# A change to a kernel

A Trainium2 kernel in Tile for eight cores. Each change is traced through the code before it is run; then its result is given, and at the end why.

## The inputs

The reference program's inputs, by name, type and shape, before any split over the cores:

~~~text
x: bfloat16 [128, 128, 512]
adj: bfloat16 [128, 128, 128]
L0_gnn_W: bfloat16 [8, 512, 64]
L0_gnn_b: bfloat16 [8, 64]
L0_gnn_a_self: bfloat16 [8, 64]
L0_gnn_a_neigh: bfloat16 [8, 64]
L1_gnn_W1: bfloat16 [1024, 512]
L1_gnn_b1: bfloat16 [1024]
L1_gnn_gamma: bfloat16 [1024]
L1_gnn_beta: bfloat16 [1024]
L1_gnn_W2: bfloat16 [512, 1024]
L1_gnn_b2: bfloat16 [512]
~~~

## The kernel

This version passes the check below.

~~~python
from concourse import mybir
import concourse.bass as bass
from concourse.libnrt import PhysicalAddress, get_dma_mask_from_physical, logical_to_physical_core_id
BF = mybir.dt.bfloat16
F32 = mybir.dt.float32
A = mybir.AluOpType
ACT = mybir.ActivationFunctionType
ET = mybir.EngineType
NB = 16
G = 2
NG = NB // G
RG = [list(range(8))]
def input_shard_spec():
    ax = ("core_a", "core_b", "hbm")
    return {"x": (ax, None, None), "adj": (ax, None, None)}
def kernel(tc, ins, outs):
    nc = tc.nc
    x, adj = ins["x"], ins["adj"]
    W, b0 = ins["L0_gnn_W"], ins["L0_gnn_b"]
    a_s, a_n = ins["L0_gnn_a_self"], ins["L0_gnn_a_neigh"]
    W1, b1 = ins["L1_gnn_W1"], ins["L1_gnn_b1"]
    gam, bet = ins["L1_gnn_gamma"], ins["L1_gnn_beta"]
    W2, b2 = ins["L1_gnn_W2"], ins["L1_gnn_b2"]
    out = outs[0]
    V, S, P_, T, SP = nc.vector, nc.scalar, nc.gpsimd, nc.tensor, nc.sync
    def bc(ap, shape):
        return ap.to_broadcast(shape)
    with (
        tc.tile_pool(name="const", bufs=1) as cp,
        tc.tile_pool(name="work", bufs=2) as wp,
        tc.tile_pool(name="ptp", bufs=2, space=bass.MemoryType.PSUM) as ptp,
        tc.tile_pool(name="pmm", bufs=2, space=bass.MemoryType.PSUM) as pmm,
        tc.tile_pool(name="pacc", bufs=1, space=bass.MemoryType.PSUM) as pacc,
        tc.tile_pool(name="php", bufs=2, space=bass.MemoryType.PSUM) as php,
        tc.tile_pool(name="dram", bufs=1, space=bass.MemoryType.DRAM) as dp,
    ):
        xs = [cp.tile([128, G, 512], BF, name=f"x{g}") for g in range(NG)]
        Wsb = cp.tile([128, 4, 512], BF, name="Wsb")
        W1n = cp.tile([128, 8, 512], BF, name="W1n")
        W2n = cp.tile([128, 4, 1024], BF, name="W2n")
        asn = cp.tile([128, 2, 512], BF, name="asn")
        b0B = cp.tile([128, 512], BF, name="b0B")
        b2B = cp.tile([128, 512], BF, name="b2B")
        An = cp.tile([128, NB, 128], BF, name="An")
        wB = cp.tile([128, NB, 128], BF, name="wB")
        cvec = cp.tile([24, 128], BF, name="cvec")
        xv = x.rearrange("(g n) c d -> g c n d", n=G)
        SP.dma_start(xs[0][:], xv[0])
        for k in range(4):
            S.dma_start(
                Wsb[:, k, :].rearrange("p (h u) -> p h u", u=64),
                W[:, k * 128:(k + 1) * 128, :].rearrange("h p u -> p h u"),
            )
        SP.dma_start(asn[:, 0, :], a_s.rearrange("h u -> (h u)").partition_broadcast(128))
        SP.dma_start(asn[:, 1, :], a_n.rearrange("h u -> (h u)").partition_broadcast(128))
        SP.dma_start(xs[1][:], xv[1])
        SP.dma_start(An[:], adj.rearrange("n c e -> c n e"))
        S.dma_start(wB[:], adj[:, 0, :].partition_broadcast(128))
        for g in range(2, NG):
            SP.dma_start(xs[g][:], xv[g])
        S.dma_start(cvec[0:8, :], b1.rearrange("(k p) -> k p", p=128))
        S.dma_start(cvec[8:16, :], gam.rearrange("(k p) -> k p", p=128))
        S.dma_start(cvec[16:24, :], bet.rearrange("(k p) -> k p", p=128))
        SP.dma_start(W1n[:], W1.rearrange("(a p) d -> p a d", p=128))
        SP.dma_start(W2n[:], W2.rearrange("(a p) h -> p a h", p=128))
        S.dma_start(b0B[:], b0.rearrange("h u -> (h u)").partition_broadcast(128))
        S.dma_start(b2B[:], b2[:].partition_broadcast(128))
        ident = cp.tile([128, 128], BF, name="ident")
        identf = cp.tile([128, 128], F32, name="identf")
        V.memset(identf[:], 0.0)
        P_.affine_select(out=identf[:], in_=identf[:], compare_op=A.not_equal, fill=1.0, base=0,
                         pattern=[[-1, 128]], channel_multiplier=1)
        V.tensor_copy(out=ident[:], in_=identf[:])
        ones1 = cp.tile([128, 1], BF, name="ones1")
        V.memset(ones1[:], 1.0)
        epsc = cp.tile([128, 1], F32, name="epsc")
        V.memset(epsc[:], 1e-5)
        hTs = []
        for i in range(2):
            h_ = cp.tile([128, 8, G, 130], BF, name=f"hT{i}")
            V.memset(h_[:, :, :, 128:130], 1.0)
            hTs.append(h_)
        Wa = cp.tile([128, 4, 16], BF, name="Wa")
        waf = cp.tile([128, 2, 4, 8], F32, name="waf")
        for t in range(2):
            tmp = wp.tile([128, 4, 512], BF, name="watmp")
            V.tensor_tensor(out=tmp[:], in0=Wsb[:], in1=bc(asn[:, t, :].unsqueeze(1), [128, 4, 512]), op=A.mult)
            V.tensor_reduce(out=waf[:, t], in_=tmp[:].rearrange("p k (h u) -> p k h u", u=64),
                            axis=mybir.AxisListType.X, op=A.add)
            V.tensor_copy(out=Wa[:, :, t * 8:(t + 1) * 8], in_=waf[:, t])
        ccol = cp.tile([128, 24], F32, name="ccol")
        gbT = cp.tile([128, 8, 2], BF, name="gbT")
        pc = ptp.tile([128, 24], BF, name="tp")
        T.transpose(pc[:], cvec[:], ident[0:24, 0:24])
        V.tensor_copy(out=ccol[:], in_=pc[:])
        V.tensor_copy(out=gbT[:, :, 0], in_=ccol[:, 16:24])
        V.tensor_scalar(out=gbT[:, :, 1], in0=ccol[:, 8:16], scalar1=-1.0 / 1024, scalar2=None, op0=A.mult)
        xTs = [cp.tile([128, 4, G, 128], BF, name=f"xT{g}") for g in range(NG)]
        sc = cp.tile([128, NB, 16], F32, name="sc")
        E8 = cp.tile([128, NB, 8, 2], BF, name="E8")
        E2 = cp.tile([128, NB, 8], BF, name="E2")
        Fb = [cp.tile([128, 4, 8, 128], BF, name=f"F{q}") for q in range(4)]
        for q in range(4):
            for gg in range(2):
                g = 2 * q + gg
                for n in range(G):
                    pt = ptp.tile([128, 4, 128], BF, name="tp")
                    for k in range(4):
                        T.transpose(pt[:, k, :], xs[g][:, n, k * 128:(k + 1) * 128], ident[:])
                    S.copy(out=xTs[g][:, :, n, :], in_=pt[:])
            ps = ptp.tile([128, 4, 16], F32, name="tp")
            for j in range(4):
                g, n = 2 * q + j // 2, j % 2
                for k in range(4):
                    T.matmul(ps[:, j, :], lhsT=xTs[g][:, k, n, :], rhs=Wa[:, k, :], start=k == 0, stop=k == 3)
            ns = slice(4 * q, 4 * q + 4)
            V.tensor_copy(out=sc[:, ns, :], in_=ps[:])
            S.activation(out=E8[:, ns], in_=bc(sc[:, ns, 8:16].unsqueeze(3), [128, 4, 8, 2]), func=ACT.Exp, scale=0.8)
            S.activation(out=E2[:, ns, :], in_=sc[:, ns, 8:16], func=ACT.Exp, scale=0.2)
            scs = wp.tile([128, 4, 8], F32, name="scs")
            V.tensor_copy(out=scs[:], in_=sc[:, ns, 0:8])
            pst = ptp.tile([32, 128], F32, name="tp")
            T.transpose(pst[:], scs[:].rearrange("p a b -> p (a b)"), identf[:])
            Fr = wp.tile([32, 128], BF, name="Fr")
            S.activation(out=Fr[:], in_=pst[:], func=ACT.Exp, scale=-0.8)
            fd = dp.tile([32, 128], BF, name=f"fd{q}")
            SP.dma_start(fd[:], Fr[:])
            SP.dma_start(Fb[q][:].rearrange("p a h i -> p (a h i)"),
                         fd[:].rearrange("a i -> (a i)").partition_broadcast(128))
        H = cp.tile([128, NB, 128], BF, name="H")
        V.tensor_scalar(out=H[:], in0=An[:], scalar1=0.0, scalar2=None, op0=A.not_equal)
        V.tensor_tensor(out=An[:], in0=H[:], in1=wB[:], op=A.mult)
        degw = cp.tile([128, NB], F32, name="degw")
        V.tensor_reduce(out=degw[:], in_=An[:], axis=mybir.AxisListType.X, op=A.add)
        def guarded_recip(dst, src):
            msk = wp.tile([128, NB], F32, name="msk")
            V.tensor_scalar(out=msk[:], in0=src, scalar1=0.0, scalar2=None, op0=A.is_gt)
            V.tensor_scalar(out=dst, in0=src, scalar1=1e-30, scalar2=None, op0=A.max)
            V.reciprocal(out=dst, in_=dst)
            V.tensor_tensor(out=dst, in0=dst, in1=msk[:], op=A.mult)
        Dn = cp.tile([128, NB], F32, name="Dn")
        guarded_recip(Dn[:], degw[:])
        pb = ptp.tile([128, NB], F32, name="tp")
        for n in range(NB):
            T.matmul(pb[:, n:n + 1], lhsT=H[:, n, :], rhs=ones1[:], start=True, stop=True)
        Bd = cp.tile([128, NB], F32, name="Bd")
        V.tensor_copy(out=Bd[:], in_=pb[:])
        Be = cp.tile([128, NB], F32, name="Be")
        guarded_recip(Be[:], Bd[:])
        HT = cp.tile([128, NB, 128], BF, name="HT")
        GT = cp.tile([128, NB, 128], BF, name="GT")
        for q in range(4):
            ns = slice(4 * q, 4 * q + 4)
            dg = wp.tile([128, 4, 128], BF, name="dg")
            U = wp.tile([128, 4, 128], BF, name="U")
            for j in range(4):
                P_.tensor_scalar(out=dg[:, j, :], in0=ident[:], scalar1=Dn[:, 4 * q + j:4 * q + j + 1], scalar2=None, op0=A.mult)
            p1 = ptp.tile([128, 4, 128], F32, name="tp")
            for j in range(4):
                T.matmul(p1[:, j, :], lhsT=H[:, 4 * q + j, :], rhs=ident[:], start=True, stop=True)
            S.copy(out=HT[:, ns, :], in_=p1[:])
            p2 = ptp.tile([128, 4, 128], F32, name="tp")
            for j in range(4):
                T.matmul(p2[:, j, :], lhsT=H[:, 4 * q + j, :], rhs=dg[:, j, :], start=True, stop=True)
            V.tensor_tensor(out=U[:], in0=p2[:], in1=bc(Be[:, ns].unsqueeze(2), [128, 4, 128]), op=A.mult)
            p3 = ptp.tile([128, 4, 128], F32, name="tp")
            for j in range(4):
                T.matmul(p3[:, j, :], lhsT=HT[:, 4 * q + j, :], rhs=U[:, j, :], start=True, stop=True)
            S.copy(out=GT[:, ns, :], in_=p3[:])
        W1T = cp.tile([128, 4, 1024], BF, name="W1T")
        for hb in range(8):
            pt = ptp.tile([128, 4, 128], BF, name="tp")
            for k in range(4):
                T.transpose(pt[:, k, :], W1n[:, hb, k * 128:(k + 1) * 128], ident[:])
            S.copy(out=W1T[:, :, hb * 128:(hb + 1) * 128], in_=pt[:])
        W2T = cp.tile([128, 8, 512], BF, name="W2T")
        for hb in range(8):
            pt = ptp.tile([128, 4, 128], BF, name="tp")
            for ob in range(4):
                T.transpose(pt[:, ob, :], W2n[:, ob, hb * 128:(hb + 1) * 128], ident[:])
            V.tensor_copy(out=W2T[:, hb, :], in_=pt[:].rearrange("p a b -> p (a b)"))
        pv = ptp.tile([128, 4, 2], F32, name="tp")
        for ob in range(4):
            for hb in range(8):
                T.matmul(pv[:, ob, :], lhsT=W2T[:, hb, ob * 128:(ob + 1) * 128], rhs=gbT[:, hb, :], start=hb == 0, stop=hb == 7)
        vc = cp.tile([128, 2, 4], F32, name="vc")
        V.tensor_copy(out=vc[:].rearrange("p a b -> p b a"), in_=pv[:])
        pvt = ptp.tile([8, 128], F32, name="tp")
        T.transpose(pvt[:], vc[:].rearrange("p a b -> p (a b)"), identf[:])
        vrow = cp.tile([8, 128], BF, name="vrow")
        V.tensor_copy(out=vrow[:], in_=pvt[:])
        vd = dp.tile([8, 128], BF, name="vd")
        vB = cp.tile([128, 2, 512], BF, name="vB")
        S.dma_start(vd[:], vrow[:])
        S.dma_start(vB[:].rearrange("p a o -> p (a o)"), vd[:].rearrange("a o -> (a o)").partition_broadcast(128))
        for hb in range(8):
            V.scalar_tensor_tensor(out=W2T[:, hb, :], in0=W2T[:, hb, :], scalar=ccol[:, 8 + hb:9 + hb],
                                   in1=vB[:, 1, :], op0=A.mult, op1=A.add)
        V.tensor_scalar(out=vB[:, 0, :], in0=vB[:, 0, :], scalar1=0.5, scalar2=None, op0=A.mult)
        V.tensor_scalar(out=b2B[:], in0=b2B[:], scalar1=0.5, scalar2=None, op0=A.mult)
        rdeg = cp.tile([128, NB], F32, name="rdeg")
        V.tensor_reduce(out=rdeg[:], in_=H[:], axis=mybir.AxisListType.X, op=A.add)
        G1 = cp.tile([128, NB], F32, name="G1")
        V.tensor_tensor(out=G1[:], in0=rdeg[:], in1=Dn[:], op=A.mult)
        stages = [dp.tile([8, G * 128 * 512], BF, name=f"stage{g}") for g in range(NG)]
        def rstd_of(dst, var):
            S.activation(out=dst, in_=var, func=ACT.Ln, bias=epsc[:])
            S.activation(out=dst, in_=dst, func=ACT.Exp, scale=-0.5)
        ys, ybs, GyTs = {}, {}, {}
        def attention(g, n):
            b = g * G + n
            if n == 0:
                GyTs[g] = wp.tile([128, 4, G, 128], BF, name="GyT")
            pf = pmm.tile([128, 512], F32, name="mm")
            for k in range(4):
                T.matmul(pf[:], lhsT=xTs[g][:, k, n, :], rhs=Wsb[:, k, :], start=k == 0, stop=k == 3)
            fe = wp.tile([128, 8, 66], BF, name="fe")
            P_.tensor_copy(out=fe[:, :, 64], in_=E2[:, b, :])
            V.tensor_tensor(out=fe[:, :, 0:64], in0=pf[:].rearrange("p (h u) -> p h u", u=64),
                            in1=bc(E2[:, b, :].unsqueeze(2), [128, 8, 64]), op=A.mult)
            Pm = wp.tile([128, 8, 128], BF, name="Pm")
            V.tensor_tensor(out=Pm[:].rearrange("p h (i t) -> p h i t", t=2),
                            in0=Fb[b // 4][:, b % 4].rearrange("p h (i t) -> p h i t", t=2),
                            in1=bc(E8[:, b].unsqueeze(2), [128, 8, 64, 2]), op=A.max)
            Pq = wp.tile([128, 8, 128], BF, name="Pq")
            V.tensor_tensor(out=Pq[:], in0=Pm[:], in1=bc(HT[:, b, :].unsqueeze(1), [128, 8, 128]), op=A.mult)
            acc = pacc.tile([128, 2, 512], F32, name="acc")
            for h in range(8):
                T.matmul(acc[:, h // 4, (h % 4) * 65:(h % 4) * 65 + 65], lhsT=Pq[:, h, :], rhs=fe[:, h, 0:65], start=True, stop=True)
            av = acc[:, :, 0:260].rearrange("p a (h u) -> p a h u", u=65)
            r = wp.tile([128, 2, 4], F32, name="r")
            V.reciprocal(out=r[:], in_=av[:, :, :, 64])
            t = wp.tile([128, 512], BF, name="t")
            V.tensor_tensor(out=t[:].rearrange("p (a h u) -> p a h u", a=2, h=4), in0=av[:, :, :, 0:64],
                            in1=bc(r[:].unsqueeze(3), [128, 2, 4, 64]), op=A.mult)
            tb = wp.tile([128, 512], BF, name="tb")
            P_.tensor_tensor(out=tb[:], in0=t[:], in1=b0B[:], op=A.add)
            z1 = wp.tile([128, 512], BF, name="z1")
            V.scalar_tensor_tensor(out=z1[:], in0=tb[:], scalar=0.0, in1=xs[g][:, n, :], op0=A.max, op1=A.add)
            st = wp.tile([128, 6], F32, name="st")
            mv = wp.tile([128, 2], F32, name="mv")
            rs = wp.tile([128, 1], F32, name="rs")
            V.bn_stats(out=st[:], in_=z1[:])
            V.bn_aggr(out=mv[:], in_=st[:])
            rstd_of(rs[:], mv[:, 1:2])
            y = wp.tile([128, 512], BF, name="y", bufs=3)
            V.tensor_scalar(out=y[:], in0=z1[:], scalar1=mv[:, 0:1], scalar2=rs[:], op0=A.subtract, op1=A.mult)
            rn = wp.tile([128, 512], BF, name="rn")
            P_.tensor_scalar(out=rn[:], in0=vB[:, 0, :], scalar1=G1[:, b:b + 1], scalar2=None, op0=A.mult)
            rn2 = wp.tile([128, 512], BF, name="rn2")
            P_.tensor_tensor(out=rn2[:], in0=rn[:], in1=b2B[:], op=A.add)
            yb = wp.tile([128, 512], BF, name="yb", bufs=2 * G + 2)
            P_.tensor_tensor(out=yb[:], in0=y[:], in1=rn2[:], op=A.add)
            ybs[b] = yb
            pg = ptp.tile([128, 4, 128], F32, name="tp")
            for k in range(4):
                T.matmul(pg[:, k, :], lhsT=y[:, k * 128:(k + 1) * 128], rhs=GT[:, b, :], start=True, stop=True)
            S.copy(out=GyTs[g][:, :, n, :], in_=pg[:])
        def hidden(g, hbs):
            hT, gy = hTs[g % 2], GyTs[g]
            for hb in hbs:
                ph = php.tile([128, G * 128], F32, name="hp")
                for k in range(4):
                    T.matmul(ph[:], lhsT=W1T[:, k, hb * 128:(hb + 1) * 128], rhs=gy[:, k].rearrange("p n c -> p (n c)"),
                             start=k == 0, stop=k == 3)
                S.activation(out=hT[:, hb, :, 0:128], in_=ph[:].rearrange("p (n c) -> p n c", c=128), func=ACT.Relu,
                             bias=ccol[:, hb:hb + 1])
        def second(g, n, ot):
            b = g * G + n
            hT = hTs[g % 2]
            pz = pmm.tile([128, 512], F32, name="mm")
            gr = ptp.tile([128, 129], F32, name="tp")
            for hb in range(8):
                T.matmul(gr[:], lhsT=hT[:, hb, n, 0:128], rhs=hT[:, hb, n, 0:129], start=hb == 0, stop=hb == 7)
                T.matmul(pz[:], lhsT=hT[:, hb, n, 0:128], rhs=W2T[:, hb, :], start=hb == 0, stop=hb == 7)
            junk = wp.tile([128, 128], BF, name="junk")
            ss = wp.tile([128, 4], F32, name="ss")
            V.scalar_tensor_tensor(out=junk[:], in0=gr[:, 0:128], scalar=1.0 / 1024, in1=ident[:], op0=A.mult, op1=A.mult,
                                   accum_out=ss[:, 0:1])
            V.tensor_scalar(out=ss[:, 1:2], in0=gr[:, 128:129], scalar1=1.0 / 1024, scalar2=None, op0=A.mult)
            V.scalar_tensor_tensor(out=ss[:, 2:3], in0=ss[:, 1:2], scalar=ss[:, 1:2], in1=ss[:, 0:1], op0=A.mult, op1=A.subtract)
            V.tensor_scalar(out=ss[:, 2:3], in0=ss[:, 2:3], scalar1=-1.0, scalar2=0.0, op0=A.mult, op1=A.max)
            rstd_of(ss[:, 3:4], ss[:, 2:3])
            z = wp.tile([128, 512], BF, name="z")
            S.activation(out=z[:], in_=pz[:], func=ACT.Identity, scale=ss[:, 3:4])
            pq = pmm.tile([128, 512], F32, name="mm")
            T.matmul(pq[:], lhsT=GT[:, b, :], rhs=z[:], start=True, stop=True)
            q = wp.tile([128, 512], BF, name="q")
            V.scalar_tensor_tensor(out=q[:], in0=ybs[b][:], scalar=2.0, in1=pq[:], op0=A.mult, op1=A.add)
            st = wp.tile([128, 6], F32, name="st2")
            mv = wp.tile([128, 2], F32, name="mv2")
            rs = wp.tile([128, 1], F32, name="rs2")
            V.bn_stats(out=st[:], in_=q[:])
            V.bn_aggr(out=mv[:], in_=st[:])
            rstd_of(rs[:], mv[:, 1:2])
            V.tensor_scalar(out=ot[:, n, :], in0=q[:], scalar1=mv[:, 0:1], scalar2=rs[:], op0=A.subtract, op1=A.mult)
        ov = out.rearrange("(r g n) c d -> g r c n d", g=NG, n=G)
        with tc.collective(replica_groups=RG, shared_outs=[s[:] for s in stages], sems=NG) as cc:
            for n in range(G):
                attention(0, n)
            for g in range(NG):
                ot = wp.tile([128, G, 512], BF, name="ot", bufs=3)
                for n in range(G):
                    hidden(g, range(n * 4, n * 4 + 4))
                    if g + 1 < NG:
                        attention(g + 1, n)
                for n in range(G):
                    second(g, n, ot)
                SP.dma_start(ov[g, 0], ot[:])
                for arm in tc.SwitchCoreId([ET.Pool, ET.SP], n=128):
                    me = arm.logical % 8
                    root = logical_to_physical_core_id(arm.logical - me, arm.node_id_4, trn_type="TRN2")
                    if me == 0:
                        if g == 0:
                            cc.wait_entry_barrier(synchronizes=[s[:] for s in stages])
                        inc = 0
                        for r in range(1, 8):
                            src = logical_to_physical_core_id(arm.logical + r, arm.node_id_4, trn_type="TRN2")
                            inc += bin(get_dma_mask_from_physical(src, root)).count("1")
                        cc.wait_inc(cc.sems[g], inc, acquire=[stages[g][:]])
                        for r in range(1, 8):
                            SP.dma_start(ov[g, r].rearrange("c n d -> n c d"),
                                         stages[g][r].rearrange("(n c d) -> n c d", n=G, c=128))
                    else:
                        pa = PhysicalAddress.from_phys(root, node_id=arm.node_id_4)
                        cc.remote_dma(stages[g][me].rearrange("(n c d) -> c n d", n=G, c=128), ot[:],
                                      remote_sem=cc.sems[g], pid=pa.pnc, routing_id=pa.rid,
                                      dma_engine_mask=get_dma_mask_from_physical(arm.pa.phys, root))
~~~

## The check

Each version is built for the chip and then run in the instruction-level simulator with its race detector on. The run must end, and the outputs must be finite and agree with the reference within bounds. A version can fail by a data race, a semaphore race, a deadlock, NaN or inf, wrong values, a read of memory that it has not written, or a refusal by the build. The simulator fills memory that was never written with NaN and refuses most reads of bytes that still belong to an earlier tile. Tile gives a tile its slot at its first write; tiles of one tag take their slots in the order in which the code first writes them, while other ready work may be reordered; a deadlock over slots is found when the kernel is built.

## Change 1, to the kernel above

~~~diff
--- before.py
+++ after.py
@@ -204,8 +204,7 @@
         V.tensor_tensor(out=G1[:], in0=rdeg[:], in1=Dn[:], op=A.mult)
         stages = [dp.tile([8, G * 128 * 512], BF, name=f"stage{g}") for g in range(NG)]
         def rstd_of(dst, var):
-            S.activation(out=dst, in_=var, func=ACT.Ln, bias=epsc[:])
-            S.activation(out=dst, in_=dst, func=ACT.Exp, scale=-0.5)
+            P_.tensor_scalar(out=dst, in0=var, scalar1=1e-5, scalar2=-0.5, op0=A.add, op1=A.pow)
         ys, ybs, GyTs = {}, {}, {}
         def attention(g, n):
             b = g * G + n
@@ -246,7 +245,7 @@
             y = wp.tile([128, 512], BF, name="y", bufs=3)
             V.tensor_scalar(out=y[:], in0=z1[:], scalar1=mv[:, 0:1], scalar2=rs[:], op0=A.subtract, op1=A.mult)
             rn = wp.tile([128, 512], BF, name="rn")
-            P_.tensor_scalar(out=rn[:], in0=vB[:, 0, :], scalar1=G1[:, b:b + 1], scalar2=None, op0=A.mult)
+            S.activation(out=rn[:], in_=vB[:, 0, :], func=ACT.Identity, scale=G1[:, b:b + 1])
             rn2 = wp.tile([128, 512], BF, name="rn2")
             P_.tensor_tensor(out=rn2[:], in0=rn[:], in1=b2B[:], op=A.add)
             yb = wp.tile([128, 512], BF, name="yb", bufs=2 * G + 2)
~~~

### Trace

1. The diff, hunk by hunk.
   - Hunk 1: `rstd_of` loses two ScalarE activations (Ln with `bias=epsc[:]`, then Exp with scale -0.5) and gains one GpSimd `tensor_scalar` with `op0=A.add`, scalar 1e-5, and `op1=A.pow`, scalar -0.5. It touches `rs`, `mv[:, 1:2]`, `ss[:, 2:4]` and `rs2`, all F32 in SBUF, and orphans `epsc`.
   - Hunk 2: `rn` moves from GpSimd `tensor_scalar` to ScalarE `activation` Identity with `scale=G1[:, b:b + 1]`. It touches `vB[:, 0, :]` (BF, 512 columns), `G1` (F32) and tag `rn`.

2. Algebra of hunk 1. Old: exp(-0.5·ln(var + 1e-5)). New: (var + 1e-5)^(-0.5). These are the same function. For var = 1 both give about 0.999995; for var = 0 both give about 316.2. Is the base ever negative? `mv[:, 1:2]` is a variance from `bn_aggr`, and `ss[:, 2:3]` passes through `op0=A.mult, op1=A.max` with 0.0, so it is at least 0. The base is at least 1e-5, up to rounding of a variance. No NaN arises from pow there.

3. Are the operands legal on GpSimd? The Trainium skill's PSUM page says GpSimd cannot touch PSUM. The three calls are `rstd_of(rs[:], mv[:, 1:2])`, `rstd_of(ss[:, 3:4], ss[:, 2:3])` and the second `rs`/`mv` pair. `rs`, `mv` and `ss` all come from `wp`, an SBUF pool; `gr`, which is in PSUM, is read only by VectorE. Shapes are [128,1] in and out, with immediate scalars. GpSimd already runs `tensor_scalar` here with a pointer scalar (`dg`). Pow as the second ALU operation on this engine is new; the Trainium skill does not say whether GpSimd has pow. No printed line refuses it, and `A.pow` would have to be an enum member, as with the other ALU operations.

4. Ordering of the new producer. For `rs`: VectorE writes `mv` through `bn_aggr`, GpSimd reads it and writes `rs`, then VectorE reads `rs` as `scalar2` for `y`. Tile follows RAW per tile across engines and emits the semaphores. For `ss`: columns 0..2 are written by VectorE, column 3 by GpSimd, and `S.activation(out=z[:], in_=pz[:], ..., scale=ss[:, 3:4])` reads column 3. That ScalarE read was a same-engine dependency before; now it crosses engines and Tile covers it likewise. In-place Exp on `dst` is gone, so one write remains.

5. Can GpSimd's queue order deadlock? In `attention`, GpSimd's code order is `fe` column 64, `tb`, rstd, `rn2`, `yb`. The rstd waits for VectorE's `z1` and statistics, which wait for `tb`, earlier in the queue. `rn2` waits for ScalarE's `rn`, which needs only `vB` and `G1`. `yb` waits for `y`, which needs the rstd, also earlier. No cycle. In `second`, rstd waits for VectorE results from `gr`, and VectorE waits on PE only. For g = 0, n = 0, then g = 3, and g = 7 with no `attention`, the same order holds. `SwitchCoreId([ET.Pool, ET.SP])` puts GpSimd work for the remote send after `second`; `ot` needs the last `rs2`, issued before that block, so the send waits on finished work rather than on anything behind it.

6. Slots. `rn` keeps bufs=2 and the same first-write order; its writer is now ScalarE and its reader `rn2` on GpSimd. For b = 2, slot 0 waits for `rn2` of b = 0, which depends on nothing later. Tags `rs`, `rs2`, `ss` are unchanged, and no space grows.

7. Values of `rn`. Identity gives func(scale·in + bias) per partition: vB[:, 0]·G1[b], the same product. Both engines compute in FP32 and round to BF. `vB[:, 0, :]` is halved by VectorE, and `G1` is written, before the first `attention`. A [128,1] F32 scale pointer is already used for `z`. The default bias is the one `z` uses with Identity, so no new constant is introduced.

8. Leftover `epsc`: it is written by `V.memset(epsc[:], 1e-5)` and never read. A tile with a writer and no reader is still released after that write. `Exp` remains in the setup loops, and its scores are untouched.

9. Weighing. No race, cycle, space or value fault follows from the code. The riskiest new access is the GpSimd pow writing `ss[:, 3:4]`, read by ScalarE as `scale`; it is closed by the SBUF allocation `ss = wp.tile([128, 4], F32, name="ss")` and Tile's dependency on that tile. The residual doubt is whether the build takes pow on GpSimd. The forecast is a pass.

Verdict before the run: it passes the check (chance of passing: 85 in 100).

### Result

The version was refused by the build.

~~~text
AssertionError: tensor_scalar on nc.gpsimd: op0=add and op1=pow must each be one of bypass, add, subtract, mult, max, min, is_equal, is_gt, is_ge, is_le, is_lt, the Pool engine's TENSOR_SCALAR op set (neuron-cc: NCC_IXCG966 "Instruction engine check failed (Pool)"; a bit-vector op pair is a Vector-engine-only form there, NCC_IBIR766). not_equal and the bit-vector ops run on nc.vector.tensor_scalar; divide, pow, mod and abs_max on neither engine's tensor_scalar
~~~

## Why change 1 failed

Another version passed the same check. Against the failing version:

~~~diff
--- before.py
+++ after.py
@@ -204,7 +204,8 @@
         V.tensor_tensor(out=G1[:], in0=rdeg[:], in1=Dn[:], op=A.mult)
         stages = [dp.tile([8, G * 128 * 512], BF, name=f"stage{g}") for g in range(NG)]
         def rstd_of(dst, var):
-            P_.tensor_scalar(out=dst, in0=var, scalar1=1e-5, scalar2=-0.5, op0=A.add, op1=A.pow)
+            S.activation(out=dst, in_=var, func=ACT.Sqrt, bias=epsc[:])
+            V.reciprocal(out=dst, in_=dst)
         ys, ybs, GyTs = {}, {}, {}
         def attention(g, n):
             b = g * G + n
~~~

The build stops at the single new line in `rstd_of`: `P_.tensor_scalar(out=dst, in0=var, scalar1=1e-5, scalar2=-0.5, op0=A.add, op1=A.pow)`. `P_` is `nc.gpsimd`. The message lists the operations that the Pool engine's `tensor_scalar` takes: bypass, add, subtract, mult, max, min, is_equal, is_gt, is_ge, is_le and is_lt. `op0=A.add` is in that list and `op1=A.pow` is not, so the assertion fires. The first `rstd_of` that the code writes is `rstd_of(rs[:], mv[:, 1:2])` in `attention(0, 0)`; the message does not say which call raised it, and any of them would.

The deciding rule comes from the message, which adds that pow runs on neither engine's `tensor_scalar`.

The passing version replaces the line by `S.activation(out=dst, in_=var, func=ACT.Sqrt, bias=epsc[:])` and `V.reciprocal(out=dst, in_=dst)`. That cures the fault: no pow is left, and 1/sqrt(var + 1e-5) is the same function. It uses the two operations that the ScalarE page advises in place of Rsqrt, in the other order: the page puts VectorE's reciprocal first and the Sqrt after it. The original kernel formed the same value with `ACT.Ln` and `ACT.Exp`, so it never asked for pow.

On a chip. The build refuses this version, so no program exists and nothing reaches a chip.

The trace in hindsight. Step 3 went wrong. It noted that pow "on this engine is new", wrote that "the Trainium skill does not say whether GpSimd has pow", and closed with "No printed line refuses it". The false move was to let the absence of a refusal, and a place in `mybir.AluOpType`, stand for acceptance by GpSimd's `tensor_scalar`.

The printed code gave a hint, not proof. The passing kernel's `P_.tensor_scalar` calls use only `op0=A.mult`, and it takes the power by `ACT.Ln` and `ACT.Exp` on ScalarE. Pow appears nowhere in it, so no passing line vouches for the operand. Knowing the Pool list would have settled the case at once.

Step 9 named the right access but closed it with the SBUF allocation of `ss`, which answers where the operand lies and not whether the operation exists. It did name the doubt that decided the case, "whether the build takes pow on GpSimd", but gave it too little weight. Steps 2, 4, 5 and 6 describe a program that was never built, so their findings on values, order and slots are not run for this version. Step 5 is also wrong that in `second` "VectorE waits on PE only": before the `rs2` call VectorE's `q` reads `ybs[b]`, which GpSimd writes, and `pq`, which needs ScalarE's `z` and through it GpSimd's `ss[:, 3:4]`. Both GpSimd writes come earlier in the code order, so this adds no cycle. The hunk 2 findings are supported only as far as the passing version, which keeps that line.

To carry over. When a change moves arithmetic into a `tensor_scalar` on `nc.gpsimd`, check `op0` and `op1` each against the operations that engine's form accepts; pow is outside the list, on the Vector engine's form too.
